# A change to a kernel

A Trainium2 kernel in raw Bass. Each change is traced through the code before it is run; then its result is given, and at the end why.

## The inputs

From the reference program:

~~~python
kernel_name = 'mk_conv_attn_hybrid_d2_conv_nhwc384_r4_0fae6f'
~~~

The reference program's inputs, by name, type and shape:

~~~text
x: float32 [8, 32, 32, 96]
L0_conv_qkv_w: float32 [96, 288]
L0_conv_qkv_b: float32 [288]
L0_conv_proj_w: float32 [96, 96]
L0_conv_proj_b: float32 [96]
L0_conv_rel_pos_h: float32 [63, 16]
L0_conv_rel_pos_w: float32 [63, 16]
L1_attn_w_attn: float32 [96, 288]
L1_attn_w_proj: float32 [96, 96]
L1_ffn_gate_w: float32 [96, 4]
L1_ffn_gate_b: float32 [4]
L1_ffn_w1: float32 [4, 96, 384]
L1_ffn_b1: float32 [4, 384]
L1_ffn_w2: float32 [4, 384, 96]
L1_ffn_b2: float32 [4, 96]
~~~

## The kernel

This version passes the check below. Parts that the changes do not touch are left out, as marked.

~~~python
from contextlib import ExitStack
import concourse.bass as bass
from concourse import mybir
F32 = mybir.dt.float32
F32R = mybir.dt.float32r
BF16 = mybir.dt.bfloat16
ALU = mybir.AluOpType
ACT = mybir.ActivationFunctionType
AX = mybir.AxisListType.X
B, HS, WS, C = 8, 32, 32, 96
T = HS * WS
NH, HD = 6, 16
P = 128
NT = T // P
HALF = 512
NC = T // HALF
PAIRS = NH // 2
NE, HID = 4, 384
HJ = HID // P
# ... lines 20 to 22 left out
WIN = 2 * HS - 1
GN_EPS, LN_EPS, GATE_EPS = 1e-5, 1e-5, 1e-9
REL_STEP = 4
REL_FILLS = HS // (2 * REL_STEP)
ATT_FILLS = NH * NT
# ... lines 28 to 30 left out
STAGES = ("p_gn", "p_qkv0", "gn", "attn1", "p_rel", "lead", "turn", "last_turn", "attn0", "qkv0", "attn0b", "norm", "mix")
LEAD = 6
QKV_AT = 2 * NT + 2
def max_cols(layer, t, kc):
    return max(0, min(HALF, (t + 1) * P - kc * HALF)) if layer else HALF
def max_steps(layer, heads):
    return [(h, t, kc) for h in heads for t in range(NT) for kc in range(NC) if max_cols(layer, t, kc)]
MAX_STEPS = {"attn0": max_steps(0, range(2, NH)), "attn1": max_steps(1, range(2, NH)), "lead": max_steps(0, range(2))}
PER_PAIR = [len(MAX_STEPS[s]) // (PAIRS - 1) for s in ("attn0", "attn1")]
# ... lines 40 to 50 stand in the diff
    if stage == "last_turn":
        return kind == "last"
    if stage in ("gn", "qkv0", "rel"):
        return kind in ("first", "second", "body")
    if stage in ("attn1", "turn", "norm", "a"):
        return kind != "first"
    return kind != "last"
# ... lines 58 to 64 stand in the diff
    return [x for x in steps(stage, kind) if x[0] in ("up", "max", "tmax", "res", "tr", "qk", "val", "val0")]
def by_act(what):
    return what[0] in ("up", "tr", "tmax", "val", "val0")
_ATT = {"attn0": 1, "attn1": 1}
_PROJ = {"norm": 1, "next_mix": 1}
_DEN = {"turn": 1, "next_mix": 1}
_GN = {"p_gn": 1, "gn": 1}
_QKV0 = {"p_qkv0": 1, "qkv0": 1}
_LEVELS = {"p_qkv0": 2, "qkv0": 2, "next_mix": 2}
_NORMS = {**_GN, **_PROJ}
INCS = {
    "xt_in": {"gn": 16}, "x0_in": {"attn0": 16}, "out_done": {"a": 16},
    "gstat": _GN, "xnt_gn": _GN,
    "var_ready": _NORMS, "ln_var": _NORMS, "rs0": _NORMS,
    "t_full": {"p_qkv0": 4, "attn1": ATT_FILLS, "attn0": QKV_AT, "qkv0": 2,
               "attn0b": ATT_FILLS - QKV_AT, "rel": 2, "a": NE * HJ, "next_mix": 7 + 2 * NT},
    "s_full": {**{s: len(m) for s, m in MAX_STEPS.items()}, "norm": 4, "a": 2 * NE},
    "m_full": {"attn1": PAIRS - 1, "lead": 1, "attn0": PAIRS - 1, "a": 1},
    "gsum_full": _GN, "gsum_free": _GN,
    "y_full": {"a": NE},
    "o_free": {s: PAIRS for s in _ATT},
# ... lines 86 to 92 stand in the diff
    "rel_lead": {"p_rel": 4 * REL_FILLS, "rel": 4 * REL_FILLS},
    "rowmax": {"attn1": PAIRS - 1, "lead": 1, "attn0": PAIRS - 1},
    "negmax_in": {"attn1": 16 * (PAIRS - 1), "lead": 16, "attn0": 16 * (PAIRS - 1), "next_mix": 16},
    "p_used": {s: ATT_FILLS for s in _ATT},
# ... lines 97 to 101 left out
    "dve_chain": {"p_gn": 8, "gn": 8, "last_turn": 2, "norm": 8, "a": 12, "next_mix": 10},
# ... lines 103 to 105 left out
INCS["ta_free"] = {"p_qkv0": 2, "rel": 2, "a": NE * HJ, "next_mix": 4}
INCS["r_free"] = {"qkv0": 2}
INCS["t_free"] |= {"p_qkv0": 2, "qkv0": 0, "rel": 0, "a": 0, "next_mix": 3 + 2 * NT}
START = 2
def kind_of(it):
# ... lines 111 to 116 stand in the diff
        return sum(table.get(p, 0) for p in parts(kind))
    return table.get(stage, 0) if there(stage, kind) else 0
def before(sem, stage, kind):
    return sum(incs(sem, s, kind) for s in STAGES[:STAGES.index(stage)])
def total(sem, kind):
    return before(sem, "mix", kind) + incs(sem, "mix", kind)
PER = {s: total(s, "body") for s in INCS}
def upto(sem, it, stage, n):
    kind = kind_of(it)
    here = START + before(sem, stage, kind) + n
    if it is None:
        return here
    here += total(sem, "first")
    if kind == "second":
        return here
    if kind == "last":
        return here + total(sem, "second") + (B - 3) * PER[sem] + total(sem, "pre")
    return it * PER[sem] + (total(sem, "second") - PER[sem] + here)
def att_t(layer, n):
    return ("attn0b", n - QKV_AT) if layer == 0 and n >= QKV_AT else (f"attn{layer}", n)
def att_m(layer, p):
    return ("attn1", p - 1) if layer else ("attn0", p - 1) if p else ("lead", 0)
def next_layer0(it):
    return kind_of(it) in ("first", "second", "body")
def next_lead(it):
    return kind_of(it) != "last"
# ... lines 143 to 148 left out
def build(nc, x_tok, x_t, consts, hots, masks, w_qkv0, b_qkv0, w_p0, b_p0, rel_h, rel_w, w_qkv1, w_p1, gate_w, gate_b,
          w1, b1, w2, b2, out):
    with ExitStack() as ctx:
        def sb(name, shape, dt=F32):
            return ctx.enter_context(nc.sbuf_tensor(name, shape, dt))
        def ps(name, shape):
            return ctx.enter_context(nc.psum_tensor(name, shape, F32))
        sems = {n: ctx.enter_context(nc.semaphore(n)) for n in INCS}
# ... lines 157 to 177 left out
        qr_in = sems["qr_in"]
        ab_in = sems["ab_in"]
        l1_in = sems["l1_in"]
# ... lines 181 to 186 left out
        ta_free = sems["ta_free"]
# ... lines 188 to 196 left out
        t_free, r_free = sems["t_free"], sems["r_free"]
        s_free = sems["s_free"]
        m_free = sems["m_free"]
        y_free = sems["y_free"]
# ... lines 201 to 206 stand in the diff
        ident = cst[:, C_ID:C_ID + P]
        group = cst[0:C, C_GRP:C_GRP + C]
        ident_b = sb("ident_b", [P, P], BF16)
        mask_q = sb("mask_q", [P, P], BF16)
# ... lines 211 to 215 left out
        w2s = sb("w2s", [P, NE * HJ, C])
# ... lines 217 to 225 left out
        xnt = sb("xnt", [C + 1, T])
        xg = sb("xg", [C + 1, T])
        xf = sb("xf", [C + 1, T])
        split = sb("split", [C, 2, 3, T], BF16)
        resid = sb("resid", [C, T])
        qr = sb("qr", [C + 1, NH, T], BF16)
        kr = sb("kr", [C + 1, NH, T], BF16)
        qa = sb("qa", [P, NH, T], BF16)
        ka = sb("ka", [P, NH, T], BF16)
        qb = sb("qb", [C + 1, NH, T], F32R)
        kb = sb("kb", [C + 1, NH, T], F32R)
# ... lines 237 to 245 left out
        au = sb("au", [C, T])
        lb = sb("lb", [C, T])
        il = sb("il", [C, T])
        att = sb("att", [C + 1, T])
        hbuf = probs
        yts = (xg[0:C, :], att[0:C, :])
# ... lines 252 to 261 left out
        psT = ps("psT", [P, 2, T])
# ... lines 263 to 271 left out
        loads = [
            (au[0:2 * HS, :], hots), (probs[:, 0, 0:2 * P], masks), (wqkv[1][:, :], w_qkv1),
            (wp[0][0:C, :], w_p0), (wp[0][C:C + 1, :], b_p0), (wp[1][:, :], w_p1), (gw[0:C, :], gate_w),
            (gw[C:C + 1, :], gate_b),
            (w1s[0:C, :].rearrange("c (e h) -> c e h", e=NE), w1.rearrange("e c h -> c e h")),
            (w1s[C:C + 1, :], b1), (w2s[:, :, :], w2.rearrange("e (j p) c -> p (e j) c", p=P)), (b2s[:, :], b2),
# ... lines 278 to 284 stand in the diff
            for sem in sems.values():
                sp.sem_inc(sem, START)
            sp.dma_start(xg[0:C, :], x_t[0]).then_inc(first_x, 16)
            for dst, src in first_loads:
                sp.dma_start(dst, src).then_inc(first_in, 16)
            for dst, src in loads:
                sp.dma_start(dst, src).then_inc(const_in, 16)
            def fill_slots(dst, src_d, s, slots, heads, done):
                for n, l in enumerate(slots):
                    sp.dma_start(dst[n * HD:(n + 1) * HD, heads, :], src_d[:, s, l, heads]).then_inc(done, 16)
            def gather(it, layer, p):
                sp.wait_ge(o_free, upto("o_free", it, f"attn{layer}", p + 1))
                for hh in range(2):
                    for c in range(NC):
                        h, j = 2 * p + hh, 32 * (2 * hh + c)
                        rows, cols = slice(h * HD, (h + 1) * HD), slice(c * HALF, (c + 1) * HALF)
                        sp.dma_start(au[rows, cols], ot[j:j + HD, p, :]).then_inc(au_in, 16)
                        sp.dma_start(lb[rows, cols], ot[j + HD:j + 2 * HD, p, :]).then_inc(au_in, 16)
            def spill_levels(it, st):
# ... lines 304 to 308 left out
                fill_slots(qr, scr_d, 0, Q_SLOTS, slice(0, NH), qr_in)
            def spill_wide(it, st):
                sp.wait_ge(wide3, upto("wide3", it, st, 1))
                sp.dma_start(scr32[:, 0:2], qb_raw[0:C, 0:2, :]).then_inc(spill_q, 16)
                sp.wait_ge(wide3, upto("wide3", it, st, 2))
# ... lines 314 to 320 stand in the diff
                    rows = slice(64 + n * HD, 64 + (n + 1) * HD)
                    sp.dma_start(qb_raw[rows, heads, :], scr32_d[:, n, heads]).then_inc(ab_in, 16)
                    sp.dma_start(kb_raw[rows, heads, :], scr32_d[:, 3 - n, heads]).then_inc(ab_in, 16)
            def slots1(it):
# ... lines 325 to 329 left out
                sp.wait_ge(rel_full, upto("rel_full", it, "mix", incs("rel_full", "mix", kind_of(it))))
                fill_slots(qr, scr1_d, 0, Q_SLOTS, slice(0, 2), l1_first)
                sp.wait_ge(spill_k, upto("spill_k", it, "mix", 16))
                fill_slots(kr, scr1_d, 1, K_SLOTS, slice(0, 2), l1_first)
                fill_slots(qr, scr1_d, 0, Q_SLOTS, slice(2, NH), l1_in)
                fill_slots(kr, scr1_d, 1, K_SLOTS, slice(2, NH), l1_in)
            def load_x(row):
                sp.dma_start(xg[0:C, :], x_t[row]).then_inc(xt_in, 16)
# ... lines 338 to 342 left out
            def attention0(it, row):
                sp.wait_ge(t_free, upto("t_free", it, "attn0", 0))
                sp.dma_start(x0[:, :, :], x_tok[row]).then_inc(x0_in, 16)
                gather(it, 0, 0)
                if next_layer0(it):
                    spill_levels(it, "qkv0")
# ... lines 349 to 358 stand in the diff
                sp.dma_start(out[row], x2[:, :, :]).then_inc(out_done, 16)
            sp.wait_ge(ta_free, upto("ta_free", None, "p_qkv0", 2))
# ... lines 361 to 368 stand in the diff
            store(0, 0)
            for it in range(1, B - 2):
                attention1(it)
                attention0(it, it + 1)
# ... lines 373 to 381 left out
        def _(pe):
            mm = nc.tensor.matmul
            def take_t(it, stage, n):
                pe.wait_ge(t_free, upto("t_free", it, stage, n - 1))
                return psT[:, t_slot(stage, n), :]
            def take_mixed(it, stage, what):
                all_fills = fills(stage, kind_of(it))
                n = all_fills.index(what)
                until = all_fills[:n - 1] if n >= 2 else []
                act = len([x for x in until if by_act(x)])
                if until and by_act(until[-1]):
                    pe.wait_ge(ta_free, upto("ta_free", it, stage, act))
                else:
                    pe.wait_ge(t_free, upto("t_free", it, stage, len(until) - act))
                return psT[:, t_slot(stage, n), :]
            def qk(layer, o, s):
# ... lines 398 to 402 left out
            def val(layer, o, half):
# ... lines 404 to 432 left out
            def max_scores(it, st, fill):
                h, t, kc = MAX_STEPS[st][fill]
                layer = 1 if st == "attn1" else 0
                n = max_cols(layer, t, kc)
                pe.wait_ge(s_free, upto("s_free", it, st, fill - 1))
                bank = psS[:, s_bank(st, fill), :]
                q, k, rows = ((qa, ka, P), (qr, kr, C))[layer]
                diagonal = layer == 1 and (t + 1) * P <= (kc + 1) * HALF
                last = mm(bank[:, 0:n], q[0:rows, h, t * P:(t + 1) * P], k[0:rows, h, kc * HALF:kc * HALF + n],
                          start=True, stop=not diagonal)
                if diagonal:
                    last = mm(bank[:, n - P:n], ident_b[:, :], mask_q[:, :], start=False, stop=True)
                last.then_inc(s_full, 1)
# ... lines 446 to 451 left out
            def attention(it, layer):
                st, v = f"attn{layer}", vs[layer]
                def scores(p, kt, hh, between):
                    h, q0, ks = 2 * p + hh, q_from(layer, kt), slice(kt * P, (kt + 1) * P)
                    ts, n = att_t(layer, (p * NT + kt) * 2 + hh)
                    if ts == "attn0b" and n < 2 and next_layer0(it):
                        pe.wait_ge(r_free, upto("r_free", it, "qkv0", n + 1))
# ... lines 459 to 461 left out
                    for c in range(NC):
                        a, b = max(q0, c * HALF), (c + 1) * HALF
                        if a < b:
                            if layer == 0:
                                mm(o[:, a:b], ka[:, h, ks], qa[:, h, a:b], start=True, stop=False)
                                last = mm(o[:, a:b], kb[:, h, ks], qb[:, h, a:b], start=False, stop=True)
                            else:
                                last = mm(o[:, a:b], kr[:, h, ks], qr[:, h, a:b], start=True, stop=a != q0)
                                if a == q0:
                                    last = mm(o[:, a:a + P], ident_b[:, :], mask_k[:, :], start=False, stop=True)
                        if c == NC - 1:
                            last.then_inc(t_full, 1)
                        between()
                def values(p, kt):
                    q0 = q_from(layer, kt)
# ... lines 477 to 480 left out
                    for hh in range(2):
                        ts, n = att_t(layer, (p * NT + kt) * 2 + hh)
                        pe.wait_ge(t_free, upto("t_free", it, ts, n + 1))
                        for c in range(NC):
                            a, j = max(q0, c * HALF), 32 * (2 * hh + c)
                            if a >= (c + 1) * HALF:
                                continue
                            end = NT if layer == 0 else (c + 1) * HALF // P
                            last = mm(psO[j:j + 2 * HD, a - c * HALF:HALF], v[:, kt, 2 * p + hh, :],
                                      probs[:, (2 * kt + hh) % 4, a:(c + 1) * HALF], start=kt == 0, stop=kt == end - 1)
# ... lines 491 to 500 stand in the diff
                    ahead = [(st, f) for f in range(p * n + skip, (p + 1) * n)] if p + 1 < PAIRS else []
                    if lead and p:
                        early = range(LEAD_EARLY) if p == 1 else range(LEAD_EARLY, len(MAX_STEPS["lead"]))
                        ahead += [("lead", f) for f in early]
                    points, sent = [0], [0]
                    def between():
                        points[0] += 1
                        until = min(len(ahead), len(ahead) * points[0] // (5 * (NT - 2)))
                        for stage, fill in ahead[sent[0]:until]:
                            if stage == "lead" and fill == 0:
                                pe.wait_ge(ab_in, upto("ab_in", it, "lead", 0))
                            max_scores(it, stage, fill)
# ... lines 513 to 517 left out
                    for kt in range(NT):
# ... lines 519 to 523 left out
                        if kt == 0 and next_q:
                            next_qkv(it, "qkv0")
# ... lines 526 to 537 left out
            def res_norm(it):
                pe.wait_ge(att_ready, upto("att_ready", it, "turn", 1))
                for b in range(NC):
                    pe.wait_ge(s_free, upto("s_free", it, "norm", b - 1))
# ... lines 542 to 546 left out
            def tr_norm(it):
                pe.wait_ge(xn_tok_ready, upto("xn_tok_ready", it, "norm", 1))
                for b in range(NC):
                    pe.wait_ge(s_free, upto("s_free", it, "norm", b + 1))
# ... lines 551 to 554 left out
            def res(it, stage, layer):
                k = C + 1 - layer
                pe.wait_ge(att_ready, upto("att_ready", it, stage, 1))
                o = take_mixed(it, stage, ("res", layer))
                for t in range(NT):
                    a = (t // 4) * HALF + (t % 4) * C
                    last = mm(o[:, a:a + C], att[0:k, t * P:(t + 1) * P], wp[layer][0:k, :], start=True, stop=True)
                last.then_inc(t_full, 1)
            def tr(it, stage, layer):
                pe.wait_ge(xn_tok_ready, upto("xn_tok_ready", it, stage, 1))
                o = take_mixed(it, stage, ("tr", layer))
                for t in range(NT):
                    last = mm(o[0:C, t * P:(t + 1) * P], xn_tok[:, t, :], ident, is_transpose=True, start=True,
                              stop=True)
                last.then_inc(t_full, 1)
            def gate_scores(it):
                pe.wait_ge(s_free, upto("s_free", it, "mix", 0))
                pe.wait_ge(m_free, upto("m_free", it, "mix", 0))
                for t in range(NT):
                    last = mm(psM[:, t * NE:(t + 1) * NE], xf[:, t * P:(t + 1) * P], gw[:, :], start=True, stop=True)
                last.then_inc(m_full, 1)
            def up(it, stage, n):
                if n == 0:
                    pe.wait_ge(s_free, upto("s_free", it, stage, 0))
                o, (x, j) = take_mixed(it, stage, ("up", n)), divmod(n, HJ)
                a = x * HID + j * P
                for c in range(NC):
# ... lines 582 to 595 stand in the diff
                        last.then_inc(s_full, 1)
                    elif c == NC - 1:
                        last.then_inc(h_used, 1)
            def back(it, stage, x):
                i = x
                pe.wait_ge(s_free, upto("s_free", it, stage, 2 * i + 2))
                pe.wait_ge(y_free, upto("y_free", it, stage, i))
                if i == 0:
                    pe.wait_ge(m_free, upto("m_free", it, stage, 1))
                    pe.wait_ge(o_free, upto("o_free", it, stage, 0))
                    pe.wait_ge(rel_free, upto("rel_free", it, stage, incs("rel_free", stage, kind_of(it))))
                for t in range(NT):
                    last = mm(psOM[:, t // 4, (t % 4) * C:(t % 4 + 1) * C], yts[x % 2][:, t * P:(t + 1) * P],
                              ident[0:C, 0:C], is_transpose=True, start=True, stop=True)
                last.then_inc(y_full, 1)
            def first_maxima(it, stage, i):
                o, (h, t) = take_mixed(it, stage, ("max", i)), divmod(i, NT)
                q, k, rows, layer = qr, kr, C, 1
                for c in range(NC):
# ... lines 615 to 618 left out
                    last = mm(o[:, c * HALF:c * HALF + n], q[0:rows, h, t * P:(t + 1) * P],
                              k[0:rows, h, c * HALF:c * HALF + n], start=True, stop=not diagonal)
                    if diagonal:
                        last = mm(o[:, c * HALF + n - P:c * HALF + n], ident_b[:, :], mask_q[:, :], start=False,
                                  stop=True)
                last.then_inc(t_full, 1)
            def mix(it):
                for what, n in steps("mix", kind_of(it)):
                    if what == "gate":
                        gate_scores(it)
                    elif what == "val0":
                        val(0, take_mixed(it, "mix", (what, n)), n)
                    elif what == "rel":
                        if n == 0:
                            pe.wait_ge(qr_in, upto("qr_in", it, "mix", 0))
                            pe.wait_ge(o_free, upto("o_free", it, "mix", 0))
                            pe.wait_ge(gate_max_ready, upto("gate_max_ready", it, "mix", incs("gate_max_ready", "mix", kind_of(it))))
# ... lines 636 to 643 stand in the diff
                        res(it, "mix", n)
                    elif what == "tr":
                        tr(it, "mix", n)
                    elif what == "qk":
                        if n == 0:
                            fs = fills("mix", kind_of(it))
                            written = len([f for f in fs[:fs.index(("tr", 0)) + 1] if by_act(f)])
                            pe.wait_ge(ta_free, upto("ta_free", it, "mix", written))
                        qk(1, take_mixed(it, "mix", ("qk", n)), n)
                    elif what == "val":
                        val(1, take_mixed(it, "mix", ("val", n)), n)
                    elif what == "max":
# ... lines 656 to 658 left out
                    elif what == "tmax":
                        first_rows(it, "mix")
            def first_rows(it, st):
                fs = fills(st, kind_of(it))
                reduced = len([f for f in fs[:fs.index(("max", 2 * NT - 1)) + 1] if not by_act(f)])
# ... lines 664 to 669 stand in the diff
            def next_qkv(it, st):
                pe.wait_ge(xnt_gn, upto("xnt_gn", it, "gn" if st == "qkv0" else "p_gn", 1))
                for s in range(2):
                    qk(0, take_t(it, st, s), s)
                if st == "p_qkv0":
                    for b in range(2):
                        val(0, take_t(it, st, 2 + b), b)
                    pe.wait_ge(ta_free, upto("ta_free", it, st, 2))
            def prologue():
                pe.wait_ge(first_in, 16 * len(first_loads))
                group_means(None, "p_gn")
                pe.wait_ge(ones_set, 1)
                next_qkv(None, "p_qkv0")
                group_means(None, "gn")
                pe.wait_ge(gsum_free, upto("gsum_free", None, "gn", 1))
                pe.wait_ge(const_in, 16 * len(loads))
                pe.wait_ge(setup, n_setup)
                pe.wait_ge(ones_set, n_ones)
# ... lines 688 to 698 stand in the diff
            attention(0, 1)
            attention(0, 0)
            mix(0)
            for it in range(1, B - 2):
                attention(it, 1)
                attention(it, 0)
                mix(it)
            attention(B - 2, 1)
# ... lines 707 to 714 stand in the diff
            o = psOM[j:j + 2 * HS, :, :].rearrange("p b (i r) -> p (b i) r", r=256)[:, :, 0:NH * HS]
            r = slice(REL_STEP * (2 * g + u), REL_STEP * (2 * g + u + 1))
            return ((dst[base:base + HS].rearrange("p h (a b) -> p a h b", b=WS)[:, r],
                     o[0:HS].rearrange("p i (h b) -> p i h b", h=NH)),
                    (dst[base + HS:base + 2 * HS].rearrange("p h (a b) -> p h a b", b=WS)[:, :, :, r],
                     o[HS:2 * HS].rearrange("p i (h a) -> p h a i", h=NH)))
        @block.scalar
        def _(act):
            A = nc.scalar.activation
            def rstd_guess(it, stage, v, lnv, y):
                act.wait_ge(var_ready, upto("var_ready", it, stage, 1))
                A(lnv, v, ACT.Ln).then_inc(ln_var, 1)
                act.wait_ge(ln_var, upto("ln_var", it, stage, 1))
                A(y, lnv, ACT.Exp, scale=-0.5).then_inc(rs0, 1)
            def exp_table():
                nc.scalar.preload_act_table_set("natural_log_exp_and_others")
            def levels_a(it, stage, layer, s):
                n = s if layer == 0 else fills(stage, kind_of(it)).index(("qk", s))
                if s == 0:
                    act.wait_ge(spill_q, upto("spill_q", it, stage, 0))
                    act.wait_ge(spill_k, upto("spill_k", it, stage, 0))
                act.wait_ge(t_full, upto("t_full", it, stage, n + 1))
                A(split[:, s, 0, :], psT[0:C, t_slot(stage, n), :], ACT.Copy, scale=(1.0, SCALE)[s]).then_inc(lvl1, 1)
            def keep_values(it, stage, layer, b):
                n = 2 + b if stage == "p_qkv0" else fills(stage, kind_of(it)).index(("val" if layer else "val0", b))
                act.wait_ge(t_full, upto("t_full", it, stage, n + 1))
                A(vs[layer][:, 4 * b:4 * b + 4, :, 0:HD],
                  psT[:, t_slot(stage, n), 0:4 * C].rearrange("p (t h d) -> p t h d", t=4, h=NH),
                  ACT.Copy).then_inc(ta_free, 1)
            def levels_b(it, stage, layer, s):
                if stage == "qkv0":
                    act.wait_ge(r_free, upto("r_free", it, stage, s + 1))
                else:
                    freed = s + 1
                    if layer == 1:
                        fs = fills(stage, kind_of(it))
                        freed = len([f for f in fs[:fs.index(("qk", s)) + 1] if not by_act(f)])
                    act.wait_ge(t_free, upto("t_free", it, stage, freed))
                A(split[:, s, 1, :], res_of[s][0:C, :], ACT.Copy).then_inc(lvl2, 1)
            def levels_c(it, stage, s):
# ... lines 755 to 757 left out
                A(wide[:, 2 * s + 1, :], split[:, s, 2, :], ACT.Copy).then_inc(wide3, 1)
            def neg_max(it, layer, p):
# ... lines 760 to 762 left out
                A(negm[layer][:, p % 2, :], psM[0:2 * NT, 0:P], ACT.Copy, scale=-1.0).then_inc(m_free, 1)
# ... lines 764 to 767 left out
            def first_negated(it, st):
                fs = fills(st, kind_of(it))
                fill = fs.index(("tmax", 0))
                act.wait_ge(t_full, upto("t_full", it, st, fill + 1))
                act.wait_ge(negmax_in, upto("negmax_in", it, st, 0))
                A(negm[1][:, 0, :], psT[0:2 * NT, t_slot(st, fill), 0:P], ACT.Copy, scale=-1.0).then_inc(ta_free, 1)
                act.wait_ge(ta_free, upto("ta_free", it, st, len([f for f in fs[:fill + 1] if by_act(f)])))
                act.dma_start(qr[C:C + 1, 0:2, :].rearrange("o h (t q) -> o (h t) q", q=P),
                              negm[1][:, 0, :]).then_inc(negmax_in, 16)
            def attention(it, layer):
                st = f"attn{layer}"
                def evacuate(p):
                    if layer == 0 and p == 0 and it is not None:
                        act.wait_ge(att_ready, upto("att_ready", it, "attn0", 0))
                    act.wait_ge(p_used, upto("p_used", it, st, 2 * NT * (p + 1)))
                    act.wait_ge(au_in, upto("au_in", it, st, 0))
                    A(ot[:, p, :], psO, ACT.Copy).then_inc(o_free, 1)
                if layer == 1:
                    exp_table()
                for p in range(PAIRS):
                    next_q = layer == 0 and next_layer0(it)
                    for kt in range(NT):
                        for hh in range(2):
# ... lines 791 to 794 left out
                            q0 = q_from(layer, kt)
                            A(probs[:, n % 4, q0:T], psT[:, t_slot(ts, m), q0:T], ACT.Exp).then_inc(t_free, 1)
# ... lines 797 to 818 left out
            def den(it, stage):
                act.wait_ge(au_in, upto("au_in", it, stage, 0))
                act.wait_ge(lvl3, upto("lvl3", it, stage, 0))
                A(il[:, :], lb[:, :], ACT.Ln).then_inc(lnl, 1)
                act.wait_ge(lnl, upto("lnl", it, stage, 1))
                A(il[:, :], il[:, :], ACT.Exp, scale=-1.0).then_inc(il0, 1)
            def rel_high(it, stage, k):
# ... lines 826 to 831 left out
                A(rows[0], rows[1], ACT.Copy).then_inc(rel_lead, 1)
                A(cols[0], cols[1], ACT.Copy).then_inc(rel_lead, 1)
            def tr(it, stage, layer):
                n = fills(stage, kind_of(it)).index(("tr", layer))
                act.wait_ge(t_full, upto("t_full", it, stage, n + 1))
                A(xnt[0:C, :], psT[0:C, t_slot(stage, n), :], ACT.Copy).then_inc(ta_free, 1)
            def gelu(it, stage, n):
                fill = fills(stage, kind_of(it)).index(("up", n))
# ... lines 840 to 845 left out
                act.wait_ge(t_full, upto("t_full", it, stage, fill + 1))
                A(hbuf[:, n % 4, :], psT[:, t_slot(stage, fill), :], ACT.Gelu).then_inc(ta_free, 1)
            def expert_out(it, stage, x):
                i = x
                act.wait_ge(y_full, upto("y_full", it, stage, max(i - 1, 0)))
                for c in range(NC):
                    act.wait_ge(s_full, upto("s_full", it, stage, 2 * i + c + 1))
                    A(yts[x % 2][:, c * HALF:(c + 1) * HALF], psS[0:C, c, :], ACT.Identity,
                      bias=b2s[:, x:x + 1]).then_inc(s_free, 1)
            def mix(it):
                for what, n in steps("mix", kind_of(it)):
                    if what == "gate":
                        act.wait_ge(gate_max_ready, upto("gate_max_ready", it, "mix", 1))
                        A(g4[:, 1], g4[:, 0], ACT.Exp).then_inc(gate_exp_ready, 1)
                    elif what == "val0":
                        keep_values(it, "mix", 0, n)
                    elif what == "rhi":
                        rel_high(it, "mix", n)
                    elif what == "tmax":
                        first_negated(it, "mix")
                    elif what == "up":
                        gelu(it, "mix", n)
                    elif what == "down" and n % HJ == HJ - 1:
                        expert_out(it, "mix", n // HJ)
                    elif what == "ln":
                        exp_table()
                        den(it, "mix")
                    elif what == "nrm":
                        exp_table()
                        rstd_guess(it, "mix", sm[:, 5, :], sm[:, 6, :], sm[:, 7, :])
                    elif what == "tr":
                        tr(it, "mix", n)
                    elif what == "qk":
                        levels_a(it, "mix", 1, n)
                    elif what == "val":
                        keep_values(it, "mix", 1, n)
                    elif what == "lev":
                        for s in range(2):
# ... lines 884 to 899 stand in the diff
                rel_high(None, "p_rel", k)
            neg_max(None, 0, 0)
            attention(None, 0)
            mix(None)
# ... lines 904 to 914 left out
            den(B - 1, "turn")
# ... lines 916 to 918 left out
        def _(pool):
# ... lines 920 to 924 left out
            def den(it):
# ... lines 926 to 928 left out
                pool.wait_ge(pool_chain, upto("pool_chain", it, "turn", 1))
                g.tensor_tensor(lb[:, :], lb[:, :], il[:, :], ALU.mult).then_inc(pool_chain, 1)
                g.tensor_tensor(att[0:C, :], il[:, :], il[:, :], ALU.add).then_inc(pool_chain, 1)
                pool.wait_ge(pool_chain, upto("pool_chain", it, "turn", 3))
# ... lines 933 to 942 stand in the diff
            level3(0, "qkv0")
            level3(0, "mix")
            for it in range(1, B - 2):
                den(it)
                level3(it, "qkv0")
                level3(it, "mix")
            den(B - 2)
            level3(B - 2, "mix")
        @block.vector
        def _(dve):
            V = nc.vector
            done = [0]
            def ready(ins):
                done[0] += 1
                ins.then_inc(setup, 1)
                dve.wait_ge(setup, done[0])
            def constants():
                dve.wait_ge(const_in, 16 * len(loads))
                dve.wait_ge(first_in, 16 * len(first_loads))
                hot = au[0:2 * HS, :]
                ready(V.tensor_copy(rell[:, :, :], relf[:, :, :]))
                ready(V.scalar_tensor_tensor(out=relr[:, :, :], in0=rell[:, :, :], scalar=cst[0:C, C_S1:C_S1 + 1],
                                             in1=relf[:, :, :], op0=ALU.mult, op1=ALU.add))
                ready(V.tensor_copy(rell[:, :, :], relr[:, :, :]))
                ready(V.scalar_tensor_tensor(out=relt[:, :, :], in0=rell[:, :, :], scalar=cst[0:C, C_S2:C_S2 + 1],
# ... lines 968 to 974 stand in the diff
                for ones in (vs[0][:, :, :, HD:2 * HD], vs[1][:, :, :, HD:2 * HD]):
                    ready(V.memset(ones, 1.0))
                ready(V.memset(mx[0][:, :, :, :], -BIG))
                ready(V.memset(mx[1][:, :, :, :], -BIG))
                while done[0] < n_setup:
                    ready(V.memset(gden[:, 3, :], 1.0))
                assert done[0] == n_setup, done[0]
            count = {}
            def link(it, stage, ins):
                key = (it, stage)
                count[key] = count.get(key, 0) + 1
# ... lines 986 to 993 left out
            def group_stats(it, st):
# ... lines 995 to 998 left out
                for c in range(NC):
                    ins = V.bn_stats(gs6[:, c, :], xg[0:C, c * HALF:(c + 1) * HALF])
# ... lines 1001 to 1020 left out
            def residual(it, stage, layer, s):
# ... lines 1022 to 1025 left out
                V.scalar_tensor_tensor(out=res_of[s][0:C, :], in0=psT[0:C, t_slot(stage, n), :],
                                       scalar=(1.0, SCALE)[s], in1=split[:, s, 0, :], op0=ALU.mult,
                                       op1=ALU.subtract).then_inc(r_free if stage == "qkv0" else t_free, 1)
            def maxima(it, st, fills):
                layer = 1 if st == "attn1" else 0
                for fill in fills:
                    h, t, kc = MAX_STEPS[st][fill]
                    dve.wait_ge(s_full, upto("s_full", it, st, fill + 1))
                    p = h // 2
                    V.reduce_max(mx[layer][:, p % 2, (h % 2) * NT + t, kc:kc + 1],
                                 psS[:, s_bank(st, fill), 0:max_cols(layer, t, kc)], AX).then_inc(s_free, 1)
                    if (fill + 1) % PER_PAIR[layer] == 0:
                        dve.wait_ge(s_free, upto("s_free", it, st, fill + 1))
                        dve.wait_ge(m_full, upto("m_full", it, st, max(p - 1 - layer, 0)))
                        V.tensor_tensor(mrow[:, p % 2, :], mx[layer][:, p % 2, :, 0], mx[layer][:, p % 2, :, 1],
                                        ALU.max).then_inc(rowmax, 1)
            def den(it, st):
# ... lines 1043 to 1048 left out
            def res(it, st, layer):
                old, new = ((x0, x1), (x1, x2))[layer]
                new_b, old_b = (x[:, :, :].rearrange("p (b t) c -> p b (t c)", b=NC) for x in (new, old))
                if layer == 0:
# ... lines 1053 to 1056 left out
                    V.tensor_tensor(new_b, o, old_b, ALU.add).then_inc(t_free, 1)
                    freed = len([f for f in fills(st, kind_of(it))[:n + 1] if not by_act(f)])
                    dve.wait_ge(t_free, upto("t_free", it, st, freed))
                else:
                    dve.wait_ge(out_done, upto("out_done", it, st, 0))
                    for b in range(NC):
                        dve.wait_ge(s_full, upto("s_full", it, st, b + 1))
                        V.tensor_tensor(new_b[:, b], psS[:, b, 0:4 * C], old_b[:, b], ALU.add).then_inc(s_free, 1)
                    dve.wait_ge(s_free, upto("s_free", it, st, 2))
# ... lines 1066 to 1078 left out
            def nrm(it, st, layer):
# ... lines 1080 to 1093 left out
            def gates(it):
# ... lines 1095 to 1116 left out
            def first_maxima(it, st, n):
                fill = fills(st, kind_of(it)).index(("max", n))
# ... lines 1119 to 1121 left out
                dve.wait_ge(t_full, upto("t_full", it, st, fill + 1))
                V.reduce_max(mrow[:, 0, n:n + 1], psT[:, t_slot(st, fill), 0:cols], AX).then_inc(t_free, 1)
            def expert_add(it, stage, x):
# ... lines 1125 to 1127 left out
                for t in range(NT):
                    y = psOM[:, t // 4, (t % 4) * C:(t % 4 + 1) * C]
                    ins = V.scalar_tensor_tensor(out=x2[:, t, :], in0=y, scalar=g4[:, 0, t, x:x + 1],
                                                 in1=x2[:, t, :], op0=ALU.mult, op1=ALU.add)
                ins.then_inc(y_free, 1)
            def norm(it):
                res(it, "norm", 1)
                nrm(it, "norm", 1)
                for b in range(NC):
                    dve.wait_ge(s_full, upto("s_full", it, "norm", 2 + b + 1))
                    V.tensor_copy(xf[0:C, b * HALF:(b + 1) * HALF], psS[0:C, b, :]).then_inc(s_free, 1)
            def rel_low(it, stage, k):
                g, u = divmod(k, 2)
                views = zip(rel_views(qa, 64, g, u), rel_views(qb, 0, g, u))
                for i, (lead, rest) in enumerate(views):
                    dve.wait_ge(rel_lead, upto("rel_lead", it, stage, 2 * k + i + 1))
                    ins = V.tensor_tensor(rest[0], rest[1], lead[0], ALU.subtract)
                ins.then_inc(rel_free, 1)
            def mix(it):
                st = "mix"
                for what, n in steps(st, kind_of(it)):
                    if what == "gate":
                        gate_max(it)
                    elif what == "gates":
                        gates(it)
                        dve.wait_ge(m_free, upto("m_free", it, st, 1))
                    elif what == "rlo":
                        rel_low(it, st, n)
                    elif what == "back":
                        expert_add(it, st, n)
                    elif what == "den":
                        den(it, st)
                    elif what == "res":
                        res(it, st, n)
                    elif what == "nrm":
                        nrm(it, st, n)
                    elif what == "qk":
                        residual(it, st, 1, n)
                    elif what == "lev":
                        dve.wait_ge(lvl2, upto("lvl2", it, st, 2))
                        V.tensor_tensor(split[:, 1, 2, :], res_of[1][0:C, :], split[:, 1, 1, :],
# ... lines 1169 to 1177 stand in the diff
                    group_var(it, "gn")
                    maxima(it, "attn1", range(per + 6, per + 22))
                    group_norm(it, "gn")
                    maxima(it, "attn1", range(per + 22, 2 * per))
                else:
                    maxima(it, "attn1", range(per, 2 * per))
                if next_lead(it):
                    maxima(it, "lead", range(len(MAX_STEPS["lead"])))
            def attention0(it):
                per = PER_PAIR[0]
                if next_layer0(it):
                    ahead = per + per * 5 // (5 * (NT - 2))
                    maxima(it, "attn0", range(ahead))
                    for s in range(2):
                        residual(it, "qkv0", 0, s)
                    maxima(it, "attn0", range(ahead, 2 * per))
                else:
                    maxima(it, "attn0", range(2 * per))
# ... lines 1196 to 1198 left out
            for s in range(2):
                residual(None, "p_qkv0", 0, s)
# ... lines 1201 to 1276 left out
~~~

## The check

Each version is built for the chip and then run in the instruction-level simulator with its race detector on. The run must end, and the outputs must be finite and agree with the reference within bounds. A version can fail by a data race, a semaphore race, a deadlock, NaN or inf, wrong values, a read of memory that it has not written, or a refusal by the build. The simulator fills memory that was never written with NaN and refuses most reads of bytes that still belong to an earlier tile. The race detector takes semaphore waits and drains, with what follows from them, as order. Queue order serves between TensorE's matmuls and transposes, except in the row-tile case below; on another engine it does not order a compute instruction's write after an earlier compute instruction's read, whatever the distance. It also counts as data races, when nothing orders them, two engines on one PSUM bank and 32-partition quadrant, reads included; two matmuls from different row tiles of one tiling mode into one bank and quadrant; and two Pool instructions in which different Q7 cores both read or both write the same 16 partitions, the cores being counted from each operand's start partition. A wait on an engine's compute instruction covers its earlier compute instructions. Most reads of SBUF or PSUM bytes last written under another tensor's name are refused, padding included.

## Change 1, to the kernel above

~~~diff
--- before.py
+++ after.py
@@ -40,11 +40,11 @@
 LEAD_EARLY = 8
 MAXES = [("max", i) for i in range(2 * NT)]
 def seq(text):
-    names = {"u": "up", "d": "down", "b": "back", "m": "max", "R": "rel", "H": "rhi", "L": "rlo", "v": "val0", "V": "val", "q": "qk"}
-    return [(names.get(w.rstrip("0123456789"), w.rstrip("0123456789")), int(w.lstrip("abcdefghijklmnopqrstuvwxyzRHLV") or 0))
+    names = {"u": "up", "D": "downa", "d": "down", "b": "back", "m": "max", "R": "rel", "H": "rhi", "L": "rlo", "v": "val0", "V": "val", "q": "qk"}
+    return [(names.get(w.rstrip("0123456789"), w.rstrip("0123456789")), int(w.lstrip("abcdefghijklmnopqrstuvwxyzDRHLV") or 0))
             for w in text.split()]
-MIX = seq("gate gates u0 u1 R0 d0 H0 L0 H1 L1 v0 u2 d1 v1 ln den R1 u3 d2 u4 H2 L2 u5 res H3 d3 nrm L3 u6 d4 d5 tr R2 H4 L4 q0 q1 lev V0 "
-          "d6 V1 H5 L5 u7 u8 R3 d7 H6 L6 H7 L7 u9 b0 d8 b1 u10 m0 m1 m2 m3 d9 m4 m5 m6 u11 m7 m8 m9 d10 m10 m11 b2 d11 m12 m13 m14 m15 b3 tmax")
+MIX = seq("gate gates u0 u1 R0 d0 H0 L0 H1 L1 v0 u2 d1 v1 ln den R1 u3 d2 u4 H2 L2 u5 res H3 d3 nrm L3 u6 d4 d5 tr R2 H4 L4 q0 q1 lev V0 d6 V1 "
+          "H5 L5 u7 u8 R3 d7 H6 L6 H7 L7 u9 b0 d8 b1 u10 m0 m1 m2 m3 D9 m4 d9 m5 u11 m6 D10 m7 d10 m8 m9 m10 b2 m11 m12 m13 D11 m14 m15 d11 tmax lead1 b3")
 def there(stage, kind):
     if stage in ("p_gn", "p_qkv0", "p_rel"):
         return kind == "first"
@@ -58,7 +58,7 @@
 def parts(kind):
     return [p for p in ("rel", "a", "next_mix") if there(p, kind)]
 def part_of(what):
-    return "a" if what[0] in ("up", "down", "back", "gate", "gates") else "rel" if what[0] in ("rel", "rhi", "rlo", "val0") else "next_mix"
+    return "a" if what[0] in ("up", "down", "downa", "back", "gate", "gates") else "rel" if what[0] in ("rel", "rhi", "rlo", "val0") else "next_mix"
 def steps(stage, kind):
     return [x for x in MIX if part_of(x) in parts(kind)]
 def fills(stage, kind):
@@ -86,7 +86,7 @@
     "lvl1": _LEVELS, "lvl2": _LEVELS, "lvl3": {"p_qkv0": 2, "qkv0": 2, "next_mix": 1},
     "lvl3_k1": {"next_mix": 1}, "wide3": {"p_qkv0": 2, "qkv0": 2},
     "spill_q": {"p_qkv0": 32, "qkv0": 32, "next_mix": 16}, "spill_k": {"p_qkv0": 32, "qkv0": 32, "next_mix": 16},
-    "qr_in": {"p_qkv0": 96, "qkv0": 96}, "ab_in": {"p_qkv0": 384, "qkv0": 384},
+    "qr_in": {"p_qkv0": 96, "qkv0": 96}, "ab_in": {"p_qkv0": 192, "qkv0": 384},
     "l1_in": {"next_mix": 192}, "l1_first": {"next_mix": 192},
     "rel_full": {"p_rel": 2 * REL_FILLS, "rel": 2 * REL_FILLS},
     "rel_free": {"p_rel": 2 * REL_FILLS, "rel": 2 * REL_FILLS},
@@ -111,6 +111,8 @@
     if it is None:
         return "first"
     return "body" if not isinstance(it, int) else {0: "second", B - 2: "pre", B - 1: "last"}.get(it, "body")
+def after(it):
+    return 0 if it is None else it + 1
 def incs(sem, stage, kind):
     table = INCS[sem]
     if stage == "mix":
@@ -201,6 +203,8 @@
         const_in = ctx.enter_context(nc.semaphore("const_in"))
         setup = ctx.enter_context(nc.semaphore("setup"))
         first_in = ctx.enter_context(nc.semaphore("first_in"))
+        hot_set = ctx.enter_context(nc.semaphore("hot_set"))
+        first_heads = ctx.enter_context(nc.semaphore("first_heads"))
         ones_set = ctx.enter_context(nc.semaphore("ones_set"))
         first_x = ctx.enter_context(nc.semaphore("first_x"))
         cst = sb("cst", [P, C_END])
@@ -278,7 +282,7 @@
             (relf[:, 0, :], rel_h), (relf[:, 1, :], rel_w),
         ]
         first_loads = [(cst[:, :], consts), (wqkv[0][0:C, :], w_qkv0), (wqkv[0][C:C + 1, :], b_qkv0)]
-        n_setup, n_ones = 25, 6
+        n_setup, n_ones = 17, 6
         block = ctx.enter_context(nc.Block())
         @block.sync
         def _(sp):
@@ -314,7 +318,7 @@
                 sp.dma_start(scr32[:, 2:4], qb_raw[0:C, 2:4, :]).then_inc(spill_k, 16)
                 sp.wait_ge(spill_q, upto("spill_q", it, st, 32))
                 sp.wait_ge(spill_k, upto("spill_k", it, st, 32))
-            def operands0(heads):
+            def operands0(heads, ab_in):
                 fill_slots(qa, scr_d, 0, Q_SLOTS[:4], heads, ab_in)
                 fill_slots(ka, scr_d, 1, K_SLOTS[:4], heads, ab_in)
                 for n in range(2):
@@ -349,10 +353,10 @@
                 gather(it, 0, 1)
                 if next_layer0(it):
                     spill_wide(it, "qkv0")
-                    operands0(slice(0, 4))
+                    operands0(slice(0, 4), ab_in)
                 gather(it, 0, 2)
                 if next_layer0(it):
-                    operands0(slice(4, NH))
+                    operands0(slice(4, NH), ab_in)
                 slots1(it)
             def store(it, row):
                 sp.wait_ge(y_free, upto("y_free", it, "mix", NE))
@@ -361,8 +365,8 @@
             load_x(1)
             spill_levels(None, "p_qkv0")
             spill_wide(None, "p_qkv0")
-            operands0(slice(0, 4))
-            operands0(slice(4, NH))
+            operands0(slice(0, 2), first_heads)
+            operands0(slice(2, NH), ab_in)
             attention0(None, 0)
             attention1(0)
             attention0(0, 1)
@@ -491,10 +495,6 @@
                         last.then_inc(p_used, 1)
                 n = PER_PAIR[layer]
                 lead = layer == 1 and next_lead(it)
-                if layer == 1:
-                    pe.wait_ge(l1_in, upto("l1_in", it, "attn1", 0))
-                    for fill in range(LEAD):
-                        max_scores(it, st, fill)
                 for p in range(PAIRS):
                     next_q = layer == 0 and p == 1 and next_layer0(it)
                     skip = LEAD if layer == 1 and p == 0 else 0
@@ -582,14 +582,15 @@
                     last = mm(o[:, c * HALF:(c + 1) * HALF], w1s[:, a:a + P], xf[:, c * HALF:(c + 1) * HALF],
                               start=True, stop=True)
                 last.then_inc(t_full, 1)
-            def down(it, stage, n):
+            def down(it, stage, n, halves):
                 x, j = divmod(n, HJ)
-                if j == 0:
-                    pe.wait_ge(s_free, upto("s_free", it, stage, 2 * x))
-                fs = fills(stage, kind_of(it))
-                written = len([f for f in fs[:fs.index(("up", n)) + 1] if by_act(f)])
-                pe.wait_ge(ta_free, upto("ta_free", it, stage, written))
-                for c in range(NC):
+                if halves[0] == 0:
+                    if j == 0:
+                        pe.wait_ge(s_free, upto("s_free", it, stage, 2 * x))
+                    fs = fills(stage, kind_of(it))
+                    written = len([f for f in fs[:fs.index(("up", n)) + 1] if by_act(f)])
+                    pe.wait_ge(ta_free, upto("ta_free", it, stage, written))
+                for c in halves:
                     last = mm(psS[0:C, c, :], w2s[:, n, :], hbuf[:, n % 4, c * HALF:(c + 1) * HALF], start=j == 0,
                               stop=j == HJ - 1)
                     if j == HJ - 1:
@@ -636,8 +637,16 @@
                         bias(it, "mix", n)
                     elif what == "up":
                         up(it, "mix", n)
+                    elif what == "downa":
+                        down(it, "mix", n, (0,))
                     elif what == "down":
-                        down(it, "mix", n)
+                        down(it, "mix", n, (1,) if ("downa", n) in MIX else (0, 1))
+                    elif what == "lead":
+                        nxt = after(it)
+                        pe.wait_ge(l1_in, upto("l1_in", nxt, "attn1", 0))
+                        pe.wait_ge(s_free, upto("s_free", nxt, "attn1", 0))
+                        for fill in range(LEAD):
+                            max_scores(nxt, "attn1", fill)
                     elif what == "back":
                         back(it, "mix", n)
                     elif what == "res":
@@ -664,6 +673,9 @@
                 pe.wait_ge(t_free, upto("t_free", it, st, reduced))
                 o = take_mixed(it, st, ("tmax", 0))
                 mm(o[0:2 * NT, 0:P], mrow[:, 0, :], ident, is_transpose=True, start=True, stop=True).then_inc(t_full, 1)
+            def keep_warm(n):
+                for _ in range(n):
+                    mm(psT[:, 1, 0:4 * C], ident, w2s[:, 0:4, :], start=True, stop=True)
             def group_means(it, st):
                 pe.wait_ge(gstat, upto("gstat", it, st, 1))
                 mm(psM[0:C, 256:258], group, gst[:, :], start=True, stop=True).then_inc(gsum_full, 1)
@@ -688,11 +700,13 @@
                 pe.wait_ge(qr_in, upto("qr_in", None, "p_rel", 0))
                 for g in range(REL_FILLS):
                     bias(None, "p_rel", g)
-                pe.wait_ge(ab_in, upto("ab_in", None, "lead", 0))
+                pe.wait_ge(first_heads, 192)
+                pe.wait_ge(hot_set, NH)
                 pe.wait_ge(rel_free, upto("rel_free", None, "lead", 0))
                 for fill in range(len(MAX_STEPS["lead"])):
                     max_scores(None, "lead", fill)
                 transpose_max(None, 0, 0)
+                pe.wait_ge(ab_in, upto("ab_in", None, "lead", 0))
             prologue()
             attention(None, 0)
             mix(None)
@@ -707,8 +721,12 @@
             attention(B - 2, 0)
             mix(B - 2)
             attention(B - 1, 1)
+            pe.wait_ge(t_free, upto("t_free", B - 1, "attn0", 0))
+            keep_warm(14)
             res_norm(B - 1)
+            keep_warm(9)
             tr_norm(B - 1)
+            keep_warm(2)
             mix(B - 1)
         def rel_views(dst, base, g, u):
             j = 2 * HS * u
@@ -884,16 +902,18 @@
                             levels_b(it, "mix", 1, s)
             exp_table()
             rstd_guess(None, "p_gn", gm[:, 3:4], gm[:, 4:5], gm[:, 5:6])
-            for s in range(2):
-                levels_a(None, "p_qkv0", 0, s)
-            for b in range(2):
-                keep_values(None, "p_qkv0", 0, b)
-            for s in range(2):
-                levels_b(None, "p_qkv0", 0, s)
+            levels_a(None, "p_qkv0", 0, 0)
+            levels_b(None, "p_qkv0", 0, 0)
+            levels_a(None, "p_qkv0", 0, 1)
+            keep_values(None, "p_qkv0", 0, 0)
+            levels_b(None, "p_qkv0", 0, 1)
+            keep_values(None, "p_qkv0", 0, 1)
             for s in range(2):
                 levels_c(None, "p_qkv0", s)
+            act.wait_ge(const_in, 16 * len(loads))
+            for h in range(NH):
+                A(kb[0:64, h, :], au[0:2 * HS, :], ACT.Copy).then_inc(hot_set, 1)
             rstd_guess(None, "gn", gm[:, 3:4], gm[:, 4:5], gm[:, 5:6])
-            act.wait_ge(const_in, 16 * len(loads))
             act.wait_ge(setup, n_setup)
             act.wait_ge(ones_set, n_ones)
             for k in range(2 * REL_FILLS):
@@ -933,10 +953,11 @@
                 g.tensor_tensor(il[:, :], att[0:C, :], lb[:, :], ALU.subtract).then_inc(pool_chain, 1)
                 pool.wait_ge(pool_chain, upto("pool_chain", it, "turn", 4))
                 g.tensor_tensor(att[0:C, :], il[:, :], au[:, :], ALU.mult).then_inc(att_ready, 1)
-            for ones in (xg[C:C + 1, :], xnt[C:C + 1, :], xf[C:C + 1, :], att[C:C + 1, :], kr[C:C + 1, :, :],
-                         kb[C:C + 1, :, :].bitcast(F32)):
+            for ones in (xg[C:C + 1, :], xnt[C:C + 1, :], xf[C:C + 1, :], att[C:C + 1, :]):
                 nc.gpsimd.memset(ones, 1.0).then_inc(ones_set, 1)
             level3(None, "p_qkv0")
+            for ones in (kr[C:C + 1, :, :], kb[C:C + 1, :, :].bitcast(F32)):
+                nc.gpsimd.memset(ones, 1.0).then_inc(ones_set, 1)
             level3(None, "qkv0")
             level3(None, "mix")
             den(0)
@@ -968,7 +989,6 @@
                                              in1=relr[:, :, :], op0=ALU.mult, op1=ALU.add))
                 for h in range(NH):
                     ready(V.tensor_copy(ka[64:128, h, :], hot))
-                    ready(V.tensor_copy(kb[0:64, h, :], hot))
                 ready(V.tensor_copy(ident_b[:, :], ident))
                 ready(V.tensor_copy(mask_q[:, :], probs[:, 0, 0:P]))
                 ready(V.tensor_copy(mask_k[:, :], probs[:, 0, P:2 * P]))
@@ -1169,9 +1189,11 @@
                                         ALU.subtract).then_inc(lvl3_k1, 1)
                     elif what == "max":
                         first_maxima(it, st, n)
+                    elif what == "lead":
+                        maxima(after(it), "attn1", range(LEAD))
             def attention1(it):
                 per = PER_PAIR[1]
-                maxima(it, "attn1", range(per))
+                maxima(it, "attn1", range(LEAD, per))
                 if next_layer0(it):
                     group_stats(it, "gn")
                     maxima(it, "attn1", range(per, per + 6))
~~~

### Trace

1. The hunks in order.
   - `seq`/`MIX`: new steps `downa` (D9 to D11) and `lead1`; later steps reordered; `part_of` extended.
   - `INCS["ab_in"]`: p_qkv0 384 to 192. `after(it)` is new.
   - New semaphores `hot_set`, `first_heads`. `n_setup` 25 to 17.
   - SP: `operands0` takes a semaphore; the prologue splits heads 0:2 / 2:6.
   - PE: the six leading attn1 maxima (psS) move from `attention` into `mix`; `down` is split by bank; `keep_warm` writes psT slot 1; the prologue waits change.
   - ACT: prologue levels reordered; ACT writes `kb[0:64]` from `au`.
   - Pool: `kr`/`kb` ones rows are set after `level3`. DVE: kb copies dropped; six maxima move into `mix`.

2. Parsing. "D9" strips to "D", which maps to `downa`, 9. "lead1" gives ("lead", 1), since all its letters are in the lstrip set. `part_of` puts `downa` in "a" and `lead` in "next_mix". Kinds first, second, body and pre have next_mix, so `lead` runs for it = None, 0..6 and serves nxt = 0..7. Every `attention(it, 1)` is served once. `fills` filters on names and holds neither new step, so slot parity stays derived from one list. The next_mix fills are res, tr, q0, q1, V0, V1, tmax plus 16 maxima, matching 7 + 2*NT.

3. Split `down`. D9 (x=3, j=0) waits `s_free` upto 6 and `ta_free` through u9, then writes bank 0. d9 has halves (1,) and writes bank 1 with no wait of its own; it follows D9 on TensorE, whose wait covered both banks. `h_used` is raised only by c == 1 and j < 2: once each at d9 and d10, as before. D11 raises `s_full` to 7 and d11 to 8; `expert_out(3)` waits 2*3+0+1 = 7 and 8. Accumulation groups are in different banks, so one start cannot clear the other's bits. Closed.

4. Reordered slots. Around u11 the fills are m4, m5, u11, m6, m7. m6 follows slot mate m5 and waits `t_free`; m7 follows u11 and waits `ta_free`, as `take_mixed` picks by `by_act(until[-1])`. Could the gelu of u11 overwrite hbuf slot 3 early? Its former user is d7, which is issued well before and is whole. ACT issues u11 before d11's `expert_out`, so m7 does not wait on anything later. Closed.

5. `lead` on TensorE. Is psS free? `max_scores` alone waits fill-1, which is -1 for fill 0 and would be too weak. The added `pe.wait_ge(s_free, upto("s_free", nxt, "attn1", 0))` demands all eight evacuations by ACT. Both banks are then empty, and ACT has no later psS access in this mix. `s_free` is next raised by DVE, only after `s_full` from these matmuls, so ACT's and DVE's increments are ordered through PE.

6. Can it deadlock? `lead` waits `l1_in` for nxt. SP issues those DMAs in `slots1(it)`, the last act of `attention0`, before `store`, which waits for b3. `slots1` needs rel_full and the level spills; R3, q0, q1 and lev all precede. DVE at `lead` waits `s_full` from PE's `lead`; PE by then needs m15 reduced (DVE did it earlier) and ACT's `expert_out(3)`, which stands before tmax. `expert_out(3)` needs y_full 2 (b1). b3 needs y_free 3 (b2 on DVE, earlier). No cycle.

7. Values in `lead`. Fills 0..5 are head 2, pair 1; DVE writes `mx[1][:, 1, ...]`. Six is below PER_PAIR 24, so no rowmax fires. `attention1` continues with `range(LEAD, per)` and PE with skip = LEAD. The old read of that mx slot precedes a rowmax that PE waited for before producing this `s_full`, so the write is ordered after it. The operands are rows 0:96 of `qr`/`kr`, while tmax's DMA writes row 96. `mrow` slot 0 is not touched. Closed.

8. The removed `l1_in` wait in `attention`: PE waits the same value earlier, and later scores follow it on that queue.

9. Operand semaphores. `operands0` issues 4 + 4 + 2*2 = 12 DMAs, 192 counts. The prologue gives `first_heads` 192 and `ab_in` 192, agreeing with the new table; `first_heads` is outside `sems`, so it starts at 0. The prologue `lead` reads heads 0 and 1 of qa and ka after `first_heads`. Heads 2 to 5 are read only after the later `ab_in` wait, which now stands after `transpose_max` and before `attention(None, 0)`.

10. ACT's kb rows. `A(kb[0:64, h, :], au[0:2 * HS, :], ACT.Copy)` follows `const_in`; kb is F32R and the engine writes it as output, as VectorE did. DMA rows 64:96 and the memset row 96 are disjoint. PE waits `hot_set` 6 before any score. `au` is next overwritten by `gather`, which waits an `o_free` that ACT raises after these copies. VectorE's own read of `au` is covered by ACT's `setup` wait. Nothing printed uses kb[0:64] as staging: the spills read `qb_raw`.

11. Setup count. DVE `ready` calls: 4 for rel, 6 for ka, 3 for ident and masks, 2 for ones, 2 for mx: 17. The assert holds. Formerly 23, so the padding loop ran twice on `gden[:, 3, :]`; now it never runs. Does anything read those bytes unwritten? The uses of gden lie in left-out lines. The loop's form is that of a filler up to a count, which suggests no reader, but the printed code does not prove it. This stays open.

12. ACT prologue order: a0, b0, a1, values 0, b1, values 1. b0 waits `t_free` 1, from DVE residual 0, which needs only a0. PE's fill 2 needs residual 0 and fill 3 needs residual 1, which needs a1. values 0 precedes b1 with no dependence back. No cycle.

13. Pool. `ones_set` reaches 6 after `level3(None, "p_qkv0")`; that level depends on ACT levels issued before ACT's wait for 6, and PE's first wait asks only 1, the same first memset as before. The late memsets touch partition 96; if level3 works on 0:96, as `split` has C rows, no 16-partition block is shared.

14. `keep_warm`. PE first waits `t_free` upto(B-1, "attn0", 0), so ACT's last exponent reads of psT are over. 384 fp32 fit one bank. `res_norm` and `tr_norm` use psS; the last mix's first up into slot 1 follows on PE with start. Inputs `ident` and `w2s` are covered by `const_in`. Both operands are fp32. The moving operand is `[P, 4, 96]` against a flat output of 384: the counts agree; whether the builder wants equal ranks is not printed, and the Trainium skill does not say.

15. Weighing. No race, cycle or wrong count was found. The riskiest new access is PE's early write of psS in `lead`, closed by the `s_free` wait at (nxt, "attn1", 0). What remains is the unseen use of `gden[:, 3, :]` and the rank of the warming operand. The forecast is that the version passes.

Verdict before the run: it passes the check (chance of passing: 77 in 100).

### Result

The version passed the check.

## Why change 1 passed

A near version failed with a semaphore race:

~~~text
SemaphoreRace: PE (I-3407) waits for semaphore $143 s_free >= 254, which can be met by Activation (I-12891) (incremented it to 254) and also by DVE (I-17077) (incremented it to 255): on hardware the wait may pass after either.
~~~

From that version to this one:

~~~diff
--- before.py
+++ after.py
@@ -45,5 +45,5 @@
             for w in text.split()]
 MIX = seq("gate gates u0 u1 R0 d0 H0 L0 H1 L1 v0 u2 d1 v1 ln den R1 u3 d2 u4 H2 L2 u5 res H3 d3 nrm L3 u6 d4 d5 tr R2 H4 L4 q0 q1 lev V0 d6 V1 "
-          "H5 L5 u7 u8 R3 d7 H6 L6 H7 L7 u9 b0 d8 b1 u10 m0 m1 m2 m3 D9 m4 d9 m5 u11 m6 D10 m7 d10 m8 m9 m10 b2 m11 m12 m13 m14 m15 D11 tmax d11 lead1 b3")
+          "H5 L5 u7 u8 R3 d7 H6 L6 H7 L7 u9 b0 d8 b1 u10 m0 m1 m2 m3 D9 m4 d9 m5 u11 m6 D10 m7 d10 m8 m9 m10 b2 m11 m12 m13 D11 m14 m15 d11 tmax lead1 b3")
 def there(stage, kind):
     if stage in ("p_gn", "p_qkv0", "p_rel"):
@@ -645,4 +645,5 @@
                         nxt = after(it)
                         pe.wait_ge(l1_in, upto("l1_in", nxt, "attn1", 0))
+                        pe.wait_ge(s_free, upto("s_free", nxt, "attn1", 0))
                         for fill in range(LEAD):
                             max_scores(nxt, "attn1", fill)
~~~

The early attn1 maxima pass `s_free` from one incrementing engine to another. In a mix that has the expert part, ACT frees the psS banks in `expert_out`. DVE then frees them in `maxima(after(it), "attn1", range(LEAD))`.

`max_scores` waits only for `fill - 1`. Fill 0 therefore asks for one less than the count at the start of attn1, and fill 1 for exactly that count. On its own, fill 0 can start before ACT's last increment, and DVE can reduce it and raise `s_free` too. Fill 1's wait could then be met by either engine.

The near version's message fits: PE waits for `s_free >= 254`, ACT raises it to 254 and DVE to 255. The waiting matmul is likely fill 1 of the lead, since the message does not name it.

The added `pe.wait_ge(s_free, upto("s_free", nxt, "attn1", 0))` holds fill 0 until ACT's last increment is in. DVE's first increment needs `s_full` from that fill, so every DVE increment now follows every ACT increment. The rule behind the message: a wait must not be one that can be met by an increment it did not count, when that increment is ordered neither after the wait nor after the increments that the wait counted. In the kernel before the change, the maxima came in the next `attention`, after the rest of `mix`. The chip was not run.

The trace in hindsight. The forecast was right. Step 5 decided it: it saw that the `fill - 1` wait is too weak and that the added wait orders ACT's increments before DVE's.

One detail there is false for the first trip: the wait "demands all eight evacuations by ACT". `mix(None)` has only the parts `rel` and `next_mix`, so none of the eight `expert_out` increments occurs in it; eight holds for `mix(0)` to `mix(6)`. Step 14 names only `const_in` for `ident`, whose own load does not raise it: `ident` is a slice of `cst`, which is in `first_loads` and is covered by PE's `first_in` wait in the prologue; of the two, only the load of `w2s` raises `const_in`. The access is ordered all the same.

The pass settles, in the simulator, the doubts of step 11 (no unwritten `gden` bytes are reported read) and step 14 (the `[P, 4, 96]` moving operand is accepted). Step 7's rowmax wait, step 13's rows of `level3`, and step 14's psS use and slot of the first `up` rested on left-out lines.

To carry over. When work is moved so that a semaphore's increments pass from one engine to another, check that each increment of the new engine is ordered after every wait that does not count it, or after the old engine's increments which that wait counts; here a wait for `fill - 1` alone lets the new engine's increment race the old engine's last one.
